# A change to a kernel

A Trainium2 kernel in raw Bass. Each change is traced through the code before it is run; then its result is given, and at the end why.

## The inputs

From the reference program:

~~~python
kernel_name = 'mk_xattn_ffn_d1_seqx_r2_d04c1f'
~~~

The reference program's inputs, by name, type and shape:

~~~text
x: float32 [8, 512, 512]
ctx_1024: float32 [8, 77, 512]
mask_BxSxS2_bk1: bool [8, 512, 77]
L0_xattn_W_merge: float32 [512, 512]
L0_xattn_b_merge: float32 [512]
L0_ffn_sim_matrix: float32 [512, 16]
L0_ffn_gates: float32 [16]
L0_ffn_q_proj: float32 [16, 512, 64]
L0_ffn_k_proj: float32 [16, 512, 64]
L0_ffn_v_proj: float32 [16, 512, 64]
L0_ffn_o_proj: float32 [16, 64, 512]
~~~

## The kernel

This version passes the check below. Parts that the changes do not touch are left out, as marked.

~~~python
from contextlib import ExitStack
import concourse.bass as bass
from concourse import mybir
ALU = mybir.AluOpType
ACT = mybir.ActivationFunctionType
AX = mybir.AxisListType
F32 = mybir.dt.float32
F32R = mybir.dt.float32r
U8 = mybir.dt.uint8
U32 = mybir.dt.uint32
P = 128
NEG_INF = -1.0e9
# ... lines 13 to 44 left out
GATES_1_SLOT, GATES_3_SLOT = 0, 1
ADD_AT = {0: (), 1: (0, 1), 2: (2,), 3: (3,), 4: (4,), 5: (5,), 6: (6,), 7: (7,)}
SUM_SLOT, NORM_SLOT, H_T_SLOT = 2, 4, 6
# ... lines 48 to 54 left out
SCORE_4_SLOT, ATT_4_SLOT = 3, 4
# ... lines 56 to 78 left out
def cross_attention_then_experts_kernel(nc, x, x_t, ctx_in, mask, merge_t, bias, sim, gates, w_qkv, w_o, out):
    B, S, D = x.shape
    C = ctx_in.shape[1]
    E = sim.shape[1]
    DH = w_qkv.shape[2] // E // 3
    TILES = S // P
    KC = D // P
    Q3 = 3 * DH
    PW = 2 * Q3
# ... lines 88 to 91 left out
    N_TILES = B * TILES
# ... lines 93 to 98 left out
    with whole:
# ... lines 100 to 103 left out
        def sem(name):
            return whole.enter_context(nc.semaphore(name))
# ... lines 106 to 137 left out
        neg_half = sb("neg_half", [P, TILES])
        eps = sb("eps", [P, 1])
# ... lines 140 to 143 left out
        room = sb("room", [P, C])
# ... lines 145 to 157 left out
        acc = [sb(f"acc{k}", [P, Q3]) for k in range(2)]
# ... lines 159 to 168 left out
        RW = sb("RW", [P, TILES, E])
# ... lines 170 to 201 left out
        psQ = [ps(f"psQ{k}") for k in range(4)]
# ... lines 203 to 234 left out
        x2_in, st_x2 = sem("x2_in"), sem("st_x2")
        res_in = [sem(f"res_in{p}") for p in range(2)]
        y_out = [sem(f"y_out{p}") for p in range(2)]
        stats_ready = sem("stats_ready")
        pow_done, norm_done = sem("pow_done"), sem("norm_done")
        h_ready = sem("h_ready")
        moved, moved_hi, moved_lo = sem("moved"), sem("moved_hi"), sem("moved_lo")
        qkv_summed, expert_added = sem("qkv_summed"), sem("expert_added")
        nat_ready = sem("nat_ready")
        v_hi, v_lo = sem("v_hi"), sem("v_lo")
        scored, neg_max_ready, exp_done = sem("scored"), sem("neg_max_ready"), sem("exp_done")
        valued, attT_out = sem("valued"), sem("attT_out")
        inv_made, probs_scaled = sem("inv_made"), sem("probs_scaled")
        mix_hi, mix_lo, mix_used = sem("mix_hi"), sem("mix_lo"), sem("mix_used")
        st_gates = sem("st_gates")
        spread_in, last_in = sem("spread_in"), [sem(f"last_in{u}") for u in range(4)]
# ... lines 251 to 257 stand in the diff
        def bodies(eng, body, seqs):
            body(0, True, False)
            body(1, True, True)
            with eng.Fori(0, LOOP) as n:
                for s, per in seqs:
                    s.enter(n, per)
                body(n + 2, True, True)
                for s, per in seqs:
                    s.leave(per, LOOP)
            body(B - 2, True, True)
            body(B - 1, True, True)
            body(B, False, True)
        def is_first(b):
            return isinstance(b, int) and b == 0
        def live(n, limit_n):
            return not isinstance(n, int) or n < limit_n
        def first_tile(b, j):
            return is_first(b) and j == 0
        def is_whole(t1):
            return isinstance(t1, int) and t1 < WHOLE
        def job_lists(k, b, qkv, lead):
            j, g = divmod(k, PAIRS)
            prepare = qkv and live(TILES * b + j + 1, N_TILES)
            cross = qkv and live(TILES * b + j + X1_LEAD, N_TILES)
            own = k >= LEAD
            return j, g, prepare, cross, (qkv if own else lead), (b if own else b - 1)
        def first_col(g):
            return E if g == 0 else 0
        def last_batch(ab):
            return isinstance(ab, int) and ab == B - 1
# ... lines 288 to 296 left out
        def bank_jobs(k, b, qkv, lead):
            j, g, prepare, cross, attn, ab = job_lists(k, b, qkv, lead)
            return (["probs"] * (attn and job(PROBS_T_AT, k, b) is not None)
                    + ["score"] * (is_first(b) and k == SCORE_4_SLOT)
                    + ["sum"] * (prepare and g == SUM_SLOT)
                    + ["score"] * (cross and g == X1_SCORE_SLOT and not first_tile(b, j))
                    + ["h"] * (prepare and g == H_T_SLOT)
                    + ["score"] * (first_tile(b, j) and g == H_T_SLOT)
# ... lines 305 to 307 left out
        def score_bank(i, ab):
            return psQ[0] if i == 3 and last_batch(ab) else psM
        def value_bank(h, ab):
            return psQ[1] if h == 1 and last_batch(ab) else psM
        def project_banks(h, ab):
            return (psQ[2], psQ[3]) if h == 1 and last_batch(ab) else (psO, psM)
# ... lines 314 to 328 left out
        with nc.Block() as block:
            @block.sync
            def _(sp):
# ... lines 332 to 371 left out
                def load_spread(b, h):
# ... lines 373 to 375 left out
                    if not is_first(b) or h:
# ... lines 377 to 387 left out
                def load_resid(b, i):
                    if not is_first(b) or i >= 2:
# ... lines 390 to 418 left out
                def body(b, qkv, lead):
                    for k in range(SLOTS):
                        j, g, prepare, cross, attn, ab = job_lists(k, b, qkv, lead)
                        t = TILES * b + j
                        if cross and g == 0 and not (is_first(b) and j == 0):
# ... lines 424 to 434 left out
                        if prepare and g == SUM_SLOT + 1:
# ... lines 436 to 441 left out
                        if prepare and g == NORM_SLOT + 1 and live(t + 2, N_TILES):
                            load_x2(t + 2)
                        if is_first(b) and qkv and k in WO_LOAD_AT:
# ... lines 445 to 447 left out
                        if is_first(b) and qkv and k == 9:
# ... lines 449 to 469 left out
            def _(pool):
# ... lines 471 to 474 left out
                pool.memset(neg_half[:], -0.5).then_inc(pool_init, 1)
                pool.memset(eps[:], LN_EPS).then_inc(pool_init, 1)
                pool.memset(half_e, -0.5).then_inc(pool_init, 1)
                pool.wait_ge(pool_init, 5)
                def limits(t1, q, p):
                    pool.drain()
                    pool.tensor_scalar(room[:], MASK[:, q, :], -1.0, -3.0e38, ALU.add, ALU.mult)
                    pool.drain()
                    pool.tensor_scalar(limit[p][:], room[:], NEG_INF, None, ALU.add).then_inc(limit_ready, 1)
                def x1_power(t1, p):
                    pool.wait_ge(x1_var_ready, t1 + 1)
                    pool.tensor_tensor(x1_scale[p][:], x1_var[p][:], neg_half[:, 0:1], ALU.pow
                                       ).then_inc(x1_scale_ready, 1)
                def powers(t, p, padded=False):
                    pool.wait_ge(stats_ready, t + 1)
                    if not padded:
                        pool.tensor_tensor(pow_tmp[:, 0:1], mv[:, 1:2], eps[:], ALU.add)
                        pool.tensor_scalar(pow_tmp[:, 1:2], mv[:, 1:2], float(D), None, ALU.mult)
                        pool.drain()
                    pool.tensor_tensor(pow_out[p][:, 0:1], pow_tmp[:, 0:1], neg_half[:, 0:1], ALU.pow
                                       ).then_inc(pow_done, 1)
                    if padded:
                        pool.tensor_scalar(pow_tmp[:, 1:2], mv[:, 1:2], float(D), None, ALU.mult)
                    pool.drain()
                    for _ in range(2):
                        pool.tensor_tensor(pow_tmp[:, 1:2], pow_tmp[:, 1:2], pow_out[p][:, 0:1], ALU.mult)
# ... lines 501 to 503 left out
                    pool.tensor_tensor(pow_out[p][:, 1:2], pow_tmp[:, 1:2], neg_half[:, 0:1], ALU.pow
                                       ).then_inc(norm_done, 1)
                pool.wait_ge(ld_mask, 16)
                for n in range(TILES):
                    if n >= 2:
                        pool.wait_ge(x1_max_ready, n - 1)
                    limits(n, n, n % 2)
                    x1_power(n, n % 2)
                    if n == 1:
                        pool.wait_ge(ld_sim, 16)
                        pool.tensor_tensor(sim_sq, sim_f, sim_f, ALU.mult)
                        for width in (2, 1):
                            pool.drain()
                            last = pool.tensor_tensor(sim_sq[:, 0:width, :], sim_sq[:, 0:width, :],
                                                      sim_sq[:, width:2 * width, :], ALU.add)
# ... lines 519 to 523 left out
                        pool.tensor_tensor(sim_rn, sim_ss, half_e, ALU.pow).then_inc(sim_rooted, 1)
                pool.wait_ge(ld_x[TILES], 32)
                pool.wait_ge(x1_max_ready, TILES - 1)
                limits(TILES, TILES, 0)
                x1_power(TILES, 0)
                powers(0, 0, padded=True)
                pool.memset(causal_f, 0.0).then_inc(pool_init, 1)
                pool.wait_ge(pool_init, 7)
                pool.affine_select(out=causal_f, in_=causal_f, compare_op=ALU.is_ge, fill=CAUSAL_FILL,
                                   base=0, pattern=[[-1, P]], channel_multiplier=1).then_inc(pool_init, 1)
                def body(b, qkv, lead):
                    for k in range(SLOTS):
                        j, g, prepare, cross, attn, ab = job_lists(k, b, qkv, lead)
                        t = TILES * b + j
                        t1, p1 = t + X1_LEAD, (j + 1) % 2
                        if prepare and g == SUM_SLOT:
                            powers(t + 1, (j + 1) % 2, padded=first_tile(b, j))
# ... lines 541 to 552 stand in the diff
                moves = Seq()
                def centre(src, dump, n):
                    act.activation(dump, src, ACT.Copy, scale=-1.0 / D, accum_out=ctx_mean[:, 0:1]).then_inc(ctx_dumped, 1)
                    act.wait_ge(ctx_dumped, n + 1)
                    act.activation(src, src, ACT.Identity, bias=ctx_mean[:, 0:1]).then_inc(centred, 1)
                def copy_whole_ctx():
                    for c in (0, 2):
                        act.wait_ge(moved, moves.step())
                        act.activation(ctx_f[0][:, c:c + 2, 0:C], ctx_bank(psT[moves.bank()]), ACT.Copy
                                       ).then_inc(moved_lo, 1)
                def copy_ctx(chunks=(0, 2), whole=None):
                    for c in chunks:
                        act.wait_ge(moved, moves.step())
                        if whole is not None:
                            act.activation(whole[:, c:c + 2, 0:C], ctx_bank(psT[moves.bank()]), ACT.Copy
                                           ).then_inc(whole_ctx, 1)
                        act.activation(ctxT[:, c:c + 2, 0, 0:C], ctx_bank(psT[moves.bank()]), ACT.Copy
                                       ).then_inc(moved_hi, 1)
                def copy_rows(p):
                    act.wait_ge(moved, moves.step())
                    act.activation(hT[p][0][:], psT[moves.bank()][:], ACT.Copy).then_inc(moved_hi, 1)
                def turned_high(t1, p):
                    act.wait_ge(xt_in, 16 * (t1 - X1_LEAD + 1))
                    act.activation(hT[p][0][:], XT[p][:], ACT.Copy).then_inc(xt_hi, 1)
# ... lines 577 to 580 left out
                def x1_high(t1, q, p, batch):
                    act.wait_ge(x1_inv_ready, t1 + 1)
                    if q == 0 and not is_first(batch):
                        act.wait_ge(G_part, TILES * batch)
                    act.activation(att[0][:, q, 0:C], sc[p][:], ACT.Copy, scale=x1_inv[p][:, 0:1]).then_inc(att_hi, 1)
                def slice_high(t):
                    act.wait_ge(cs_in, 16 * (t + 1))
                    act.activation(cs[0][0:C, :], cs_raw[0:C, :], ACT.Copy).then_inc(cs_hi, 1)
                def w_high(g):
                    act.wait_ge(ld_w[g], 16)
                    act.activation(Wv[0][:, :, w_cols(g)], W_raw[:, :, w_cols(g)], ACT.Copy).then_inc(w_hi, 1)
                def merge_high(n):
                    act.wait_ge(ld_merge[n], 16)
                    act.activation(merge_first[0][n], merge_raw[:, n, :], ACT.Copy).then_inc(merge_hi, 1)
                def G_high(n):
                    act.wait_ge(G_part, TILES * (n + 1))
                    act.activation(G[0][0:C, :], psO[0:C, :], ACT.Copy).then_inc(G_hi, 1)
                def load_spread(b, h):
# ... lines 599 to 601 left out
                    if not is_first(b) or h:
# ... lines 603 to 614 left out
                act.activation(bias_hi, bias_f, ACT.Copy).then_inc(bias_made, 1)
                moves.step()
                x1_exp(0, 0)
                x1_high(0, 0, 0, 0)
# ... lines 619 to 621 left out
                x1_high(1, 1, 1, 0)
# ... lines 623 to 625 left out
                x1_high(2, 2, 0, 0)
# ... lines 627 to 629 left out
                x1_high(3, 3, 1, 0)
                merge_high(3)
                act.wait_ge(ld_gates, 16)
                act.activation(gate_e, gate_e, ACT.Exp, scale=-1.0).then_inc(gate_e_made, 1)
# ... lines 634 to 640 left out
                act.activation(simn[0], sim_f, ACT.Copy).then_inc(sim_hi, 1)
# ... lines 642 to 650 left out
                def body(b, qkv, lead):
                    for k in range(SLOTS):
                        j, g, prepare, cross, attn, ab = job_lists(k, b, qkv, lead)
                        t = TILES * b + j
                        t1, p1, q1 = t + X1_LEAD, (j + 1) % 2, (j + 1) % TILES
                        if qkv and is_first(b) and k == SCORE_4_SLOT:
                            moves.step()
                        if qkv and is_first(b) and k == PAIRS:
                            act.wait_ge(pool_init, 8)
                            act.activation(ident_r[:], ident[:], ACT.Copy).then_inc(const_ready, 1)
                            act.activation(causal_r[:], causal_f, ACT.Copy).then_inc(const_ready, 1)
                        if qkv and is_first(b) and k in WO_AT:
                            n = WO_AT[k]
                            act.wait_ge(ld_wo[2 * n // OC], 16)
                            act.activation(Wo[0][:, n, :], Wo_raw[:, n, :], ACT.Copy).then_inc(wo_hi, 1)
                        if qkv and k == SPREAD_SLOT:
                            load_spread(b, 0)
                        if attn and job(SCALE_AT, k, b) is not None:
                            i = job(SCALE_AT, k, b)
                            rows = probs[i % 2][:, 0:(i + 1) * P]
                            act.wait_ge(inv_made, TILES * ab + i + 1)
                            act.activation(rows, rows, ACT.Copy, scale=p_inv[i % 2][:, 0:1]).then_inc(probs_scaled, 1)
                        if attn and job(PROBS_T_AT, k, b) is not None:
                            i = job(PROBS_T_AT, k, b)
                            act.wait_ge(moved, moves.step())
                            if not is_first(ab) or i >= 2:
                                act.wait_ge(valued, 2 * ab + i // 2)
                            act.activation(keys_of(probsT[i // 2][0], i),
                                           psT[moves.bank()][:, 0:(i + 1) * P].rearrange("p (s l) -> p s l", l=P),
                                           ACT.Copy).then_inc(moved_hi, 1)
                        if cross and g == X1_HIGH_SLOT and not is_whole(t1):
                            turned_high(t1, p1)
                        if prepare and g == SUM_SLOT:
                            moves.step()
                        if cross and g == X1_SCORE_SLOT and not first_tile(b, j):
                            moves.step()
                        if prepare and g == H_T_SLOT:
# ... lines 688 to 693 stand in the diff
                            act.wait_ge(moved, moves.step())
                            if not isinstance(b, int) or bt >= 1:
                                act.wait_ge(scored, TILES * bt)
                                act.wait_ge(valued, 2 * bt)
                            src = psT[moves.bank()][:, 0:2 * P].rearrange("p (a s) -> p a s", a=2)
                            act.activation(qkT[:, :, i * P:(i + 1) * P], src, ACT.Copy).then_inc(moved_hi, 1)
                            act.activation(V[0][:, i, :, :], v_twice(i), ACT.Copy).then_inc(v_hi, 1)
                        if qkv and k in GATES_T_AT:
                            moves.step()
                        if qkv and k == CENTRE_AT and live(b + 2, B):
                            act.wait_ge(ctx_raw_in, 16 * (b + 1))
                            centre(ctx_raw[0:C, :], probs[0][0:C, :], b + 2)
                        if qkv and k in CTX_T_AT and live(b + 2, B):
                            copy_ctx(CTX_T_AT[k])
                        if qkv and k == G_OUT_AT and live(b + 1, B):
                            G_high(b + 1)
                        if attn and job(MIX_AT, k, b) is not None:
                            h, u = job(MIX_AT, k, b)
                            m = 8 * ab + 4 * h + u
                            act.wait_ge(mix_made, m + 1)
                            if not isinstance(m, int) or m >= 2:
                                act.wait_ge(mix_used, m - 1)
                            act.activation(mixedT[0][:, 2 * (u % 2):2 * (u % 2) + 2, :], spread[:, 2 * u:2 * u + 2, :], ACT.Copy
                                           ).then_inc(mix_hi, 1)
                        if attn and job(SCORES_AT, k, b) is not None:
                            i = job(SCORES_AT, k, b)
                            act.wait_ge(neg_max_ready, TILES * ab + i + 1)
                            act.activation(probs[i % 2][:, 0:(i + 1) * P], score_bank(i, ab)[:, 0:(i + 1) * P], ACT.Exp,
                                           bias=neg_mx[i % 2][:, 1:2], scale=HEAD_SCALE,
                                           accum_out=p_sum[i % 2][:]).then_inc(exp_done, 1)
                        if attn and job(VALUES_AT, k, b) is not None:
                            h = job(VALUES_AT, k, b)
                            act.wait_ge(valued, 2 * ab + h + 1)
                            act.activation(attT[:], value_bank(h, ab)[:, 0:2 * P], ACT.Copy).then_inc(attT_out, 1)
                        if qkv and g == GATES_1_SLOT:
# ... lines 729 to 738 stand in the diff
                            x1_high(t1, q1, p1, b + (j + X1_LEAD) // TILES)
                        if qkv and g == SLICE_SLOT and live(t + 2, N_TILES):
                            slice_high(t + 2)
                bodies(act, body, [(moves, MOVES)])
            @block.vector
            def _(dve):
                own, moves, his = Seq(), Seq(), Seq()
                def link(ins):
                    ins.then_inc(own_done, 1)
                    dve.wait_ge(own_done, own.step())
                def lo(dst, cols, dst_hi, view=None):
                    moves.step()
                    bank = psT[moves.bank()]
                    src = bank[:, cols] if view is None else view(bank)
                    dve.wait_ge(moved_hi, his.step())
                    dve.tensor_tensor(dst, src, dst_hi.bitcast(F32), ALU.subtract).then_inc(moved_lo, 1)
                def low_rows(p):
# ... lines 756 to 762 left out
                def x1_moments(t1, p, tile):
# ... lines 764 to 767 left out
                    if not isinstance(t1, int) or t1 >= 2:
                        dve.wait_ge(x1_scale_ready, t1 - 1)
                    dve.tensor_scalar(x1_var[p][:], x1_mv[:, 1:2], LN_EPS, float(D), ALU.add, ALU.mult
                                      ).then_inc(x1_var_ready, 1)
                def x1_limit(t1, p):
                    dve.wait_ge(moved, moves.step())
                    bank = psT[moves.bank()]
                    if is_whole(t1):
                        dve.wait_ge(x1_scale_ready, t1 + 1)
                        dve.wait_ge(limit_ready, t1 + 1)
                        dve.scalar_tensor_tensor(out=sc[p][:], in0=bank[:, 0:C], scalar=x1_scale[p][:, 0:1],
                                                 in1=limit[p][:], op0=ALU.mult, op1=ALU.min).then_inc(moved_lo, 1)
                    else:
                        dve.tensor_copy(sc[p][:], bank[:, CP:CP + C])
                        dve.drain()
                        dve.tensor_tensor(sc[p][:], bank[:, 0:C], sc[p][:], ALU.add).then_inc(moved_lo, 1)
# ... lines 784 to 786 left out
                        dve.scalar_tensor_tensor(out=sc[p][:], in0=sc[p][:], scalar=x1_scale[p][:, 0:1],
                                                 in1=limit[p][:], op0=ALU.mult, op1=ALU.min)
# ... lines 789 to 793 left out
                def x1_low(t1, q, p):
                    dve.wait_ge(att_hi, t1 + 1)
                    dve.scalar_tensor_tensor(out=att[1][:, q, 0:C], in0=sc[p][:], scalar=x1_inv[p][:, 0:1],
                                             in1=att[0][:, q, 0:C].bitcast(F32), op0=ALU.mult, op1=ALU.subtract
                                             ).then_inc(att_lo, 1)
                def slice_low(t):
                    dve.wait_ge(cs_hi, t + 1)
                    dve.tensor_tensor(cs[1][0:C, :], cs_raw[0:C, :], cs[0][0:C, :].bitcast(F32), ALU.subtract
                                      ).then_inc(cs_lo, 1)
                def w_low(g):
                    dve.wait_ge(w_hi, g + 1)
                    cols = w_cols(g)
                    dve.tensor_tensor(Wv[1][:, :, cols], W_raw[:, :, cols], Wv[0][:, :, cols].bitcast(F32),
                                      ALU.subtract).then_inc(w_lo, 1)
# ... lines 808 to 814 left out
                def add_x2(t):
# ... lines 816 to 819 left out
                    dve.tensor_tensor(X2[:], psT[moves.bank()][:], X2[:], ALU.add).then_inc(moved_lo, 1)
                    return n
                def row_stats(n, padded=False):
# ... lines 823 to 826 left out
                    if padded:
                        dve.drain()
                        last = dve.tensor_scalar(pow_tmp[:, 0:1], mv[:, 1:2], LN_EPS, None, ALU.add)
                    last.then_inc(stats_ready, 1)
                def normalise(t, p):
                    dve.wait_ge(pow_done, t + 1)
                    dve.tensor_scalar(H[:], X2[:], mv[:, 0:1], pow_out[p][:, 0:1], ALU.subtract, ALU.mult
                                      ).then_inc(h_ready, 1)
                def read_logits(t, p):
                    dve.wait_ge(norm_done, t + 1)
                    dve.scalar_tensor_tensor(out=logit[:], in0=psQ[0][:, 0:E], scalar=pow_out[p][:, 1:2],
                                             in1=neg_sig[:], op0=ALU.mult, op1=ALU.add)
                    dve.drain()
                def gates_1(t):
                    link(dve.max(top[:], logit[:]))
                    dve.tensor_scalar(gate_bias[:], top[:, 0:1], -1.0, 0.0, ALU.mult, ALU.min).then_inc(gate_in_ready, 1)
                    dve.max_index(top_at[:], top[:], logit[:])
                    link(dve.tensor_scalar(none_open[:], top[:, 0:1], 0.0, -1.0, ALU.is_le, ALU.mult))
                    link(dve.tensor_scalar(spare[:], top_at[:, 0:2], -float(E), none_open[:, 0:1], ALU.add, ALU.mult))
                def gates_3(t, j):
                    dve.wait_ge(gate_exp_ready, t + 1)
                    link(dve.scalar_tensor_tensor(out=weight[:], in0=logit[:], scalar=0.0, in1=gate_exp[:],
                                                  op0=ALU.is_gt, op1=ALU.mult))
                    for n in range(2):
                        link(dve.scalar_tensor_tensor(out=weight[:], in0=rev[:], scalar=spare[:, n:n + 1], in1=weight[:],
                                                      op0=ALU.is_equal, op1=ALU.add))
                    link(dve.tensor_reduce(gate_sum[:], weight[:], AX.X, ALU.add))
                    link(dve.reciprocal(gate_inv[:], gate_sum[:]))
                    dve.tensor_scalar(RW[:, j, :], weight[:], gate_inv[:, 0:1], None, ALU.mult).then_inc(rw_ready, 1)
                def add_experts(b, j, g):
                    n = SLOTS * b + PAIRS * j + g
                    dve.wait_ge(qkv_summed, n + 1)
                    if g == 0:
                        dve.wait_ge(rw_ready, TILES * b + j + 1)
                    for e in range(2):
                        src = psQ[g % 4][:, first_col(g) + e * Q3:first_col(g) + (e + 1) * Q3]
                        w = RW[:, j, 2 * g + e:2 * g + e + 1]
# ... lines 864 to 872 stand in the diff
                dve.memset(cs[0][:].bitcast(F32), 1.0)
                dve.memset(cs[1][:].bitcast(F32), 0.0).then_inc(dve_init, 1)
                dve.wait_ge(pool_init, 5)
                dve.wait_ge(ld_x[0], 16)
                x1_moments(0, 0, x_first[0])
                moves.step()
                moves.step()
                dve.wait_ge(ld_x[1], 16)
                x1_moments(1, 1, x_first[1])
                dve.wait_ge(bias_made, 1)
                dve.tensor_tensor(bias_lo, bias_f, bias_hi.bitcast(F32), ALU.subtract).then_inc(bias_made, 1)
                x1_limit(0, 0)
                dve.wait_ge(ld_x[2], 16)
                x1_moments(2, 0, x_first[2])
                x1_invert(0, 0)
                x1_limit(1, 1)
                x1_low(0, 0, 0)
# ... lines 890 to 907 left out
                link(dve.tensor_scalar(gate_e, gate_e, 1.0, None, ALU.add))
                link(dve.reciprocal(gate_e, gate_e))
                link(dve.tensor_scalar(neg_sig[:], gate_e, -1.0, None, ALU.mult))
                slice_low(0)
                G_low(0)
                dve.wait_ge(sim_rooted, 1)
                for c in range(KC):
                    last = dve.tensor_tensor(sim_f[:, c, :], sim_f[:, c, :], sim_rn, ALU.mult)
                last.then_inc(sim_normed, 1)
                dve.wait_ge(ld_x[TILES], 32)
                x1_moments(TILES, 0, x_first[TILES])
                x2_moved = add_x2(None)
                row_stats(x2_moved, padded=True)
                dve.wait_ge(sim_hi, 1)
                dve.tensor_tensor(simn[1], sim_f, simn[0].bitcast(F32), ALU.subtract).then_inc(sim_lo, 1)
                low_ctx()
                normalise(0, 0)
                w_low(0)
# ... lines 926 to 932 stand in the diff
                        t = TILES * b + j
                        tp = j % 2
                        t1, p1, q1 = t + X1_LEAD, (j + 1) % 2, (j + 1) % TILES
                        if attn and job(INVERT_AT, k, b) is not None:
                            i = job(INVERT_AT, k, b)
                            a = TILES * ab + i
                            dve.wait_ge(exp_done, a + 1)
                            if not isinstance(b, int) or a >= 2:
                                dve.wait_ge(probs_scaled, a - 1)
                            dve.reciprocal(p_inv[i % 2][:], p_sum[i % 2][:]).then_inc(inv_made, 1)
                        if qkv and g == GATES_1_SLOT:
                            dve.wait_ge(qkv_summed, SLOTS * b + k + 1)
                            read_logits(t, tp)
                            gates_1(t)
                        if qkv and g == GATES_3_SLOT:
# ... lines 948 to 957 stand in the diff
                                x1_limit(TILES, 0)
                                w_low(PAIRS - 1)
                            if g == ATT_4_SLOT:
                                x1_invert(TILES, 0)
                                low_rows(1)
                            if g == ATT_4_SLOT + 1:
                                x1_low(TILES, 0, 0)
                            if g == ATT_4_SLOT + 2:
                                dve.wait_ge(x1_in, 32)
                                x1_moments(t1, p1, x_next)
                        if is_first(b) and qkv and k == PAIRS + 1:
                            x1_low(X1_LEAD, 1, 1)
                        if qkv and g == PAIRS - 1:
                            dve.wait_ge(expert_added, 2 * (SLOTS * b + k + 1))
                            qk_of = [a[:, 0:2 * DH].rearrange("p (a d) -> p a d", a=2).unsqueeze(2).broadcast_to(
                                [P, 2, 2, DH]) for a in acc]
                            dve.tensor_tensor(nat[tp][:, 0:4 * DH].rearrange("p (a r d) -> p a r d", a=2, r=2),
                                              qk_of[0], qk_of[1], ALU.add).then_inc(nat_ready, 1)
                            dve.tensor_tensor(nat[tp][:, 4 * DH:5 * DH], acc[0][:, 2 * DH:Q3], acc[1][:, 2 * DH:Q3],
                                              ALU.add).then_inc(nat_ready, 1)
                        if qkv and is_first(b) and k in WO_AT:
# ... lines 979 to 982 left out
                        if attn and job(Y_AT, k, b) is not None:
# ... lines 984 to 988 left out
                                dve.wait_ge(mix_used, 4 * h2 + 4)
                            dve.wait_ge(res_in[i % 2], 16 * (h2 + 1))
                            dve.tensor_tensor(resid[i % 2][:], project_banks(i // 2, ab)[i % 2][:], resid[i % 2][:], ALU.add
                                              ).then_inc(y_ready, 1)
                        if attn and job(SCORES_AT, k, b) is not None:
                            i = job(SCORES_AT, k, b)
                            dve.wait_ge(scored, TILES * ab + i + 1)
                            link(dve.tensor_reduce(neg_mx[i % 2][:, 0:1], score_bank(i, ab)[:, 0:(i + 1) * P], AX.X, ALU.max,
                                                   negate=True))
                            dve.tensor_scalar(neg_mx[i % 2][:, 1:2], neg_mx[i % 2][:, 0:1], HEAD_SCALE, None, ALU.mult
                                              ).then_inc(neg_max_ready, 1)
                        if attn and job(PROBS_T_AT, k, b) is not None:
                            i = job(PROBS_T_AT, k, b)
                            lo(keys_of(probsT[i // 2][1], i), None, keys_of(probsT[i // 2][0], i),
                               lambda bank: bank[:, 0:(i + 1) * P].rearrange("p (s l) -> p s l", l=P))
                        if cross and g == X1_HIGH_SLOT and not is_whole(t1):
# ... lines 1005 to 1010 stand in the diff
                            low_rows((j + 1) % 2)
                        n = tile_copies(k, b, qkv, lead)
                        if n is not None:
                            bt = b - 1 if k <= LATE_QK else b
                            cols = slice(n * P, (n + 1) * P)
                            moves.step()
                            dve.wait_ge(moved_hi, his.step())
                            dve.tensor_tensor(kT_lo[:, cols], psT[moves.bank()][:, P:2 * P],
                                              qkT[:, 1, cols].bitcast(F32), ALU.subtract)
                            dve.tensor_tensor(qkT[DH:P, 0, cols], psT[moves.bank()][DH:P, 0:P],
                                              qkT[DH:P, 0, cols].bitcast(F32), ALU.subtract).then_inc(moved_lo, 1)
                            dve.wait_ge(v_hi, TILES * bt + n + 1)
                            dve.tensor_tensor(V[1][:, n, :, :], v_twice(n), V[0][:, n, :, :].bitcast(F32),
                                              ALU.subtract).then_inc(v_lo, 1)
                        if qkv and k in GATES_T_AT:
                            n = 2 * b + GATES_T_AT[k]
                            dve.wait_ge(moved, moves.step())
                            if not is_first(b) or GATES_T_AT[k]:
# ... lines 1029 to 1037 left out
                            dve.tensor_tensor(mixedT[1][:, 2 * (u % 2):2 * (u % 2) + 2, :], spread[:, 2 * u:2 * u + 2, :],
                                              mixedT[0][:, 2 * (u % 2):2 * (u % 2) + 2, :].bitcast(F32), ALU.subtract
                                              ).then_inc(mix_lo, 1)
                        if attn and job(MIX_AT, k, b) is not None:
                            h, u = job(MIX_AT, k, b)
                            if h == 1 and last_batch(ab):
                                dve.wait_ge(last_in[u], 32)
                            else:
                                dve.wait_ge(spread_in, 32 * (2 * ab + h + 1))
                            dve.wait_ge(attT_out, 2 * ab + h + 1)
                            pair_of = spread[:, 2 * u:2 * u + 2, :]
                            dve.tensor_tensor(pair_of, pair_of, attT[:].unsqueeze(1).broadcast_to([P, 2, 2 * P]), ALU.mult
                                              ).then_inc(mix_made, 1)
                        if prepare and g == SUM_SLOT:
                            row_stats(x2_moved, padded=first_tile(b, j))
                        if cross and g == X1_MOMENTS_SLOT and not first_tile(b, j):
                            dve.wait_ge(x1_in, 32 * (t + 1))
# ... lines 1055 to 1062 stand in the diff
                            slice_low(t + 2)
                bodies(dve, body, [(own, OWN_STEPS), (moves, MOVES), (his, HIS)])
            @block.tensor
            def _(pe):
                moves, his = Seq(), Seq()
                def next_bank(ready, value, has_high=True):
                    n = moves.step()
                    if has_high:
                        his.step()
                    if not isinstance(n, int) or n >= 3:
                        pe.wait_ge(moved_lo, n - 2)
                    pe.wait_ge(ready, value)
                    return psT[moves.bank()]
                def move_rows(tile, ready, value):
                    bank = next_bank(ready, value)
                    for c in range(KC):
                        last = pe.transpose(bank[:, c * P:(c + 1) * P], tile[:, c * P:(c + 1) * P], ident[:])
                    last.then_inc(moved, 1)
                def move_ctx(tile, n, chunks=(0, 2)):
                    for c in chunks:
                        bank = ctx_bank(next_bank(centred, n + 1, has_high=not (isinstance(n, int) and n == 0)))
# ... lines 1084 to 1133 left out
                move_ctx(ctx_first[1], 1)
                move_rows(H, h_ready, 1)
                since_h, since_qk = [0], [0]
                def body(b, qkv, lead):
                    qk_moved = {2: moves.now() - since_qk[0]}
                    probs_moved = {}
                    for k in range(SLOTS):
                        j, g, prepare, cross, attn, ab = job_lists(k, b, qkv, lead)
                        t = TILES * b + j
                        tp = j % 2
                        if qkv:
                            n = SLOTS * b + k
                            if k == 0:
                                pe.wait_ge(moved_lo, moves.now() - since_h[0])
                            elif g == 0:
                                pe.wait_ge(moved_lo, h_moved)
                            if is_first(b) and k == 0:
# ... lines 1151 to 1157 stand in the diff
                                    last = pe.matmul(psQ[g % 4][:, 0:first_col(g) + PW], a[:, c * P:(c + 1) * P],
                                                     w[:, c, E + g * PW - first_col(g):E + (g + 1) * PW],
                                                     start=(c == 0 and m == 0), stop=(c == KC - 1 and m == 2))
                            last.then_inc(qkv_summed, 1)
                        if attn and job(PROBS_T_AT, k, b) is not None:
                            i = job(PROBS_T_AT, k, b)
                            bank = next_bank(probs_scaled, TILES * ab + i + 1)
                            for s in range(i + 1):
                                last = pe.transpose(bank[:, s * P:(s + 1) * P], probs[i % 2][:, s * P:(s + 1) * P],
                                                    ident[:])
                            last.then_inc(moved, 1)
                            probs_moved[i] = moves.now()
                        if qkv and is_first(b) and k == SCORE_4_SLOT:
                            x1_whole_score(TILES)
                        if prepare and g == SUM_SLOT:
                            sum_x2(t + 1, b + (j + 1) // TILES)
                        if cross and g == X1_SCORE_SLOT and not first_tile(b, j):
                            x1_score(t + X1_LEAD, (j + 1) % 2)
                        if prepare and g == H_T_SLOT:
                            move_rows(H, h_ready, t + 2)
                            h_moved, h_count = moves.now(), moves.k
                        if first_tile(b, j) and g == H_T_SLOT:
# ... lines 1180 to 1188 left out
                        if qkv and k in GATES_T_AT:
                            h = GATES_T_AT[k]
                            bank = next_bank(rw_ready, TILES * b + 2 * h + 2, has_high=False)
                            for s in range(2):
                                last = pe.transpose(bank[0:E, place(s)], RW[:, 2 * h + s, :], ident[:])
# ... lines 1194 to 1196 left out
                        if attn and job(SCORES_AT, k, b) is not None:
# ... lines 1198 to 1200 left out
                            elif last_batch(ab) and i == 3:
                                pass
                            elif i % 2 == 1:
                                pe.wait_ge(exp_done, TILES * ab + i)
                            elif i == 2 or not is_first(ab):
                                pe.wait_ge(y_ready, TILES * ab + i)
                            pe.wait_ge(moved_lo, qk_moved[i])
                            if is_first(ab) and i == 0:
# ... lines 1209 to 1233 left out
                        if qkv and k in G_AT and live(b + 1, B):
                            q = G_AT[k]
                            if q == 0 and not is_first(b):
# ... lines 1237 to 1240 left out
                        if attn and job(PROJECT_AT, k, b) is not None:
                            h, u, parts = job(PROJECT_AT, k, b)
                            h2 = 2 * ab + h
                            if u == 0 and parts[0] == 0:
                                pe.wait_ge(wo_lo, OC)
                                pe.wait_ge(attT_out, h2 + 1)
                                if h == 0:
                                    pe.wait_ge(G_lo, min(ab + 2, B) if isinstance(ab, int) else ab + 2)
                                elif not last_batch(ab):
# ... lines 1250 to 1267 left out
def kernel(x, ctx_1024, mask_BxSxS2_bk1, L0_xattn_W_merge, L0_xattn_b_merge, L0_ffn_sim_matrix, L0_ffn_gates,
# ... lines 1269 to 1273 left out
    E, D, DH = L0_ffn_q_proj.shape
# ... lines 1275 to 1277 left out
    qkv = _np.stack([_np.asarray(w) for w in (L0_ffn_q_proj, L0_ffn_k_proj, L0_ffn_v_proj)], 2)
# ... lines 1279 to 1302 left out
~~~

## The check

Each version is built for the chip and then run in the instruction-level simulator with its race detector on. The run must end, and the outputs must be finite and agree with the reference within bounds. A version can fail by a data race, a semaphore race, a deadlock, NaN or inf, wrong values, a read of memory that it has not written, or a refusal by the build. The simulator fills memory that was never written with NaN and refuses most reads of bytes that still belong to an earlier tile.

## Change 1, to the kernel above

~~~diff
--- before.py
+++ after.py
@@ -251,7 +251,7 @@
         mix_made = sem("mix_made")
         even_projected, y_ready = sem("even_projected"), sem("y_ready")
         gate_in_ready, gate_exp_ready, rw_ready = sem("gate_in_ready"), sem("gate_exp_ready"), sem("rw_ready")
-        own_done = sem("own_done")
+        own_done, pair_scaled = sem("own_done"), sem("pair_scaled")
         MOVES, HIS, OWN_STEPS = 24, 14, 4 * (3 + 5) + 4
         LOOP = B - 4
         PLACED = 32
@@ -541,12 +541,9 @@
                         if cross and g == X1_MOMENTS_SLOT:
                             pool.wait_ge(x1_in, 32 * (t1 - X1_LEAD + 1))
                             pool.wait_ge(x1_max_ready, t1 - 1)
-                            if first_tile(b, j):
-                                limits(t1, (j + 1) % TILES, p1)
-                                x1_power(t1, p1)
-                            else:
-                                x1_power(t1, p1)
-                                limits(t1, (j + 1) % TILES, p1)
+                            pool.tensor_tensor(room[:, 0:1], neg_half[:, 0:1], eps[:], ALU.add)
+                            limits(t1, (j + 1) % TILES, p1)
+                            x1_power(t1, p1)
                 bodies(pool, body, [])
             @block.scalar
             def _(act):
@@ -688,6 +685,7 @@
                             copy_rows((j + 1) % 2)
                         if first_tile(b, j) and g == H_T_SLOT:
                             moves.step()
+                            x1_high(TILES, 0, 0, 1)
                         i = tile_copies(k, b, qkv, lead)
                         if i is not None:
                             bt = b - 1 if k <= LATE_QK else b
@@ -729,10 +727,13 @@
                             act.wait_ge(gate_in_ready, t + 1)
                             act.activation(gate_exp[:], logit[:], ACT.Exp, bias=gate_bias[:, 0:1]
                                            ).then_inc(gate_exp_ready, 1)
+                        if first_tile(b, j) and g == GATES_3_SLOT:
+                            act.wait_ge(rw_ready, 1)
+                            for e in range(2):
+                                act.activation(acc[e][:], psQ[0][:, first_col(0) + e * Q3:first_col(0) + (e + 1) * Q3],
+                                               ACT.Copy, scale=RW[:, 0, e:e + 1]).then_inc(pair_scaled, 1)
                         if qkv and is_first(b) and k == SCORE_4_SLOT:
                             x1_exp(TILES, 0)
-                        if qkv and is_first(b) and k == ATT_4_SLOT:
-                            x1_high(TILES, 0, 0, 1)
                         if cross and g == (PAIRS - 1 if first_tile(b, j) else X1_SCORE_SLOT):
                             x1_exp(t1, p1)
                         if cross and g == (PAIRS - 1 if first_tile(b, j) else X1_INV_SLOT):
@@ -864,9 +865,14 @@
                         if g == 0:
                             dve.tensor_scalar(acc[e][:], src, w, None, ALU.mult).then_inc(expert_added, 1)
                         else:
-                            dve.wait_ge(expert_added, 2 * n + e - 1)
+                            onto_scaled = first_tile(b, j) and g == 1
+                            if onto_scaled:
+                                dve.wait_ge(pair_scaled, 2)
+                            else:
+                                dve.wait_ge(expert_added, 2 * n + e - 1)
                             dve.scalar_tensor_tensor(out=acc[e][:], in0=src, scalar=w, in1=acc[e][:],
-                                                     op0=ALU.mult, op1=ALU.add).then_inc(expert_added, 1)
+                                                     op0=ALU.mult, op1=ALU.add
+                                                     ).then_inc(expert_added, 3 if onto_scaled and e == 0 else 1)
                 dve.memset(ctxT[:].bitcast(F32), 0.0)
                 for part in range(2):
                     dve.memset(att[part][:].bitcast(F32), 0.0)
@@ -926,7 +932,6 @@
                 low_rows(0)
                 for g in range(1, 4):
                     w_low(g)
-                slice_low(1)
                 def body(b, qkv, lead):
                     for k in range(SLOTS):
                         j, g, prepare, cross, attn, ab = job_lists(k, b, qkv, lead)
@@ -948,10 +953,15 @@
                             gates_3(t, j)
                         if first_tile(b, j) and g == PAIRS - 1:
                             x1_limit(t1, p1)
+                        if first_tile(b, j) and g < 2:
+                            w_low(g + 4)
+                        if first_tile(b, j) and g == 1:
+                            slice_low(1)
                         for n in ADD_AT[g] if qkv else []:
-                            add_experts(b, j, n)
+                            if not (first_tile(b, j) and n == 0):
+                                add_experts(b, j, n)
                         if first_tile(b, j):
-                            if g < 3:
+                            if g == 2:
                                 w_low(g + 4)
                             if g == SCORE_4_SLOT:
                                 normalise(1, 1)
@@ -1005,6 +1015,8 @@
                             turned_low(t1, p1)
                         if prepare and g == SUM_SLOT:
                             x2_moved = add_x2(t + 1)
+                        if prepare and g == NORM_SLOT and not first_tile(b, j):
+                            normalise(t + 1, 1 - tp)
                         if cross and g == X1_SCORE_SLOT and not first_tile(b, j):
                             x1_limit(t1, p1)
                         if prepare and g == H_T_SLOT and not first_tile(b, j):
@@ -1055,8 +1067,6 @@
                             x1_moments(t1, p1, H[:])
                         if cross and g == (PAIRS - 1 if first_tile(b, j) else X1_INV_SLOT):
                             x1_invert(t1, p1)
-                        if prepare and g == NORM_SLOT and not first_tile(b, j):
-                            normalise(t + 1, 1 - tp)
                         if cross and g == X1_LOW_SLOT and not first_tile(b, j):
                             x1_low(t1, q1, p1)
                         if qkv and g == SLICE_SLOT and live(t + 2, N_TILES):
@@ -1151,7 +1161,9 @@
                                 pe.wait_ge(sim_lo, 1)
                             if is_first(b) and k < PAIRS:
                                 pe.wait_ge(w_lo, k + 1)
-                            if not isinstance(b, int) or n >= 4:
+                            if is_first(b) and k == 4:
+                                pe.wait_ge(pair_scaled, 2)
+                            elif not isinstance(b, int) or n >= 4:
                                 pe.wait_ge(expert_added, 2 * (n - 3))
                             for c in range(KC):
                                 for m, (a, w) in enumerate(products(hT[tp], Wv)):
~~~

### Trace

1. The diff, in order.
   - `pair_scaled` is a new semaphore.
   - Pool: one extra `tensor_tensor` into `room[:, 0:1]`, then `limits` before `x1_power` on every tile.
   - ACT: `x1_high(TILES, 0, 0, 1)` goes from slot 4 to slot 6 of the first tile. In slot 1, two scaled copies go from `psQ[0]` to `acc[0]` and `acc[1]`.
   - DVE: pair 0 of the first tile is dropped, and pair 1 waits on `pair_scaled` and increments by 3, then by 1.
   - DVE: `slice_low(1)` and `w_low(4)`, `w_low(5)` move, and `normalise` moves earlier inside slot 4.
   - PE: at k=4 the wait becomes `pair_scaled >= 2`.

2. Counts of `expert_added`. With pair 0 done by DVE, pairs 0 and 1 left 4. Now pair 1 with e=0 gives 3 and e=1 gives 4.
   - Pair 2 waits for `2 * 2 + 0 - 1` = 3 and then 4, which are exactly the updates that wrote `acc[0]` and `acc[1]`.
   - PE at n=5 waits for 4 (pair 1 has read `psQ[1]`), and at n=6 for 6.
   - Slot 7 waits for 16: 4 plus six pairs of 2 is 16. A middle batch has the old arithmetic, since `first_tile` is false for a register `b`.
   - No remaining wait needs a value of 1 or 2. The count stays in step.

3. Is an increment of 3 allowed on a vector instruction? The Trainium skill's overview lists compute semaphores as incremented by 1 and DMA ones by 16. It shows no refusal of another immediate. This remains a small build risk that the printed lines do not settle.

4. The ACT copies. Who has written `psQ[0]` and `RW[:, 0, :]`? PE's k=0 matmul increments `qkv_summed`, DVE waits for 1, reads the logits, runs `gates_1` and `gates_3`, and writes `RW` with `rw_ready`. ACT waits for `rw_ready >= 1`, so both are complete and the logits read of the bank is over.
   - The bank's next writer is PE at k=4, which waits for both copies. ACT and PE therefore never meet in that bank, and DVE no longer reads it for pair 0.
   - `acc` has no earlier reader. DVE's pair 1 waits for `pair_scaled >= 2` before e=0, which covers both e.
   - The operands are legal: ACT reads PSUM and writes fp32 SBUF, with a [P, 1] scale as other copies use.

5. Can that handshake deadlock? DVE's slot 1 finishes `gates_3` before the pair 1 wait. It needs `gate_exp_ready` from ACT's printed block, which stands before the new copies. ACT's copies need only `rw_ready`, and PE reaches k=3 without `expert_added`. At k=4 PE needs ACT slot 1 and `w_lo >= 5`, and DVE does `w_low(4)` in slot 0. `w_low(5)` comes before pair 1 and needs `w_hi` 6; no printed body line makes `w_high`, and the prologue lines are left out. No cycle shows.

6. `slice_low(1)` in DVE slot 1. The first tile's `sum_x2(1, ...)` is in PE slot 2. DVE reaches the slice before any slot 1 add. Its slot 1 waits need PE only up to k=1, so PE waiting for the slice cannot hold it back. The next one, `slice_low(t + 2)`, keeps the count order 2, 3. The reuse guard for `cs_raw` sits in left-out lines.

7. `x1_high(TILES, ...)` in ACT slot 6. DVE's slot 5 `x1_low(TILES, 0, 0)` waits for `att_hi >= 5`, now after `copy_rows`. Does that close a circle?
   - `copy_rows` needs PE's `move_rows(H, h_ready, 2)` in slot 6. PE gets there with `expert_added` 6 (DVE slot 2) and `h_ready` 2 (DVE slot 3).
   - `x1_high` needs `x1_inv_ready` 5, made at DVE slot 4 before `low_rows(1)`.
   - `low_rows(1)` in DVE slot 4 itself needs ACT's `copy_rows` of slot 6, so DVE could not pass slot 4 without PE slot 6 in the old order either.
   - Only the `x1_high` right behind `copy_rows` is added to the path, and its inputs exist. The order is acyclic.

8. Lifetimes around that delay. `sc[0]` and `x1_inv[0]` are next rewritten for t1=6, in DVE's program after `x1_low(4)`, which waited on `att_hi`. `att[0][:, 0, :]` still waits for `G_part >= 4`. The next increment, `x1_high(5, 1, 1)`, is at k=8 or later, so `att_hi` order stays 5, 6. ACT's `moves` steps are unchanged.

9. Pool. Does the new write to `room[:, 0:1]` overtake an older read of `room` by the last instruction of `limits`? Between two calls in the body lies `powers`, once per tile, with `pool.drain()` in it; before the first body call lies `powers(0, 0, padded=True)`. The drain at the start of `limits` separates the new write from the full write of `room`. `neg_half` and `eps` were initialised and waited on through `pool_init`.
   - The swap leaves `x1_power` after `limits`. `limits` waits for nothing from DVE, and both `limit[p]` and `x1_scale[p]` are guarded by `x1_max_ready >= t1 - 1`.
   - In the whole-tile branch DVE waits for both semaphores. In the other branch the waits are in left-out lines 784 to 786, before an instruction that uses both operands.

10. `normalise(t + 1, 1 - tp)` earlier in slot 4. Its input `X2` and `mv` come from slot 2, and `pow_done >= t + 2` from Pool's slot 2, which needs `stats_ready` of that same DVE slot. Both precede it.
    - It writes `H`, and `x1_moments(t1, p1, H[:])` reads an x1 tile from `H`. If `X1_MOMENTS_SLOT` were 4, the order would flip and the moments would be wrong. The constant is left out.
    - Inside a slot, `x1_limit` stands before `x1_moments` and needs the scale, so the moments lie in a slot before the score slot. The score comes after slot 2's sum in `bank_jobs`. Nothing printed puts the moments in slot 4.
    - If `x1_limit` shares slot 4, `normalise` does not step `moves`, so bank rotation is unaffected. PE's transpose of `H` is slot 6.

11. Weighing. Counts, bank sharing and the moved slots all close. The riskiest new access is ACT's read of `psQ[0]` with its write of `acc`, closed by `act.wait_ge(rw_ready, 1)`, `dve.wait_ge(pair_scaled, 2)` and PE's `pe.wait_ge(pair_scaled, 2)`. Left over are the increment of 3 and the unseen moments slot. The forecast is a pass.

Verdict before the run: it passes the check (chance of passing: 77 in 100).

### Result

The version passed the check.

## Why change 1 passed

A near version failed with a semaphore race:

~~~text
SemaphoreRace: DVE (I-2169) waits for semaphore $187 expert_added >= 2, which can be met by Activation (I-1213) (incremented it to 2) and also by DVE (I-2167) (incremented it to 3): on hardware the wait may pass after either.
~~~

From that version to this one (the hunks that bear on the fault; one other is left out):

~~~diff
--- before.py
+++ after.py
@@ -252,5 +252,5 @@
         even_projected, y_ready = sem("even_projected"), sem("y_ready")
         gate_in_ready, gate_exp_ready, rw_ready = sem("gate_in_ready"), sem("gate_exp_ready"), sem("rw_ready")
-        own_done = sem("own_done")
+        own_done, pair_scaled = sem("own_done"), sem("pair_scaled")
         MOVES, HIS, OWN_STEPS = 24, 14, 4 * (3 + 5) + 4
         LOOP = B - 4
@@ -731,5 +732,5 @@
                             for e in range(2):
                                 act.activation(acc[e][:], psQ[0][:, first_col(0) + e * Q3:first_col(0) + (e + 1) * Q3],
-                                               ACT.Copy, scale=RW[:, 0, e:e + 1]).then_inc(expert_added, 1)
+                                               ACT.Copy, scale=RW[:, 0, e:e + 1]).then_inc(pair_scaled, 1)
                         if qkv and is_first(b) and k == SCORE_4_SLOT:
                             x1_exp(TILES, 0)
@@ -865,7 +866,12 @@
                             dve.tensor_scalar(acc[e][:], src, w, None, ALU.mult).then_inc(expert_added, 1)
                         else:
-                            dve.wait_ge(expert_added, 2 * n + e - 1)
+                            onto_scaled = first_tile(b, j) and g == 1
+                            if onto_scaled:
+                                dve.wait_ge(pair_scaled, 2)
+                            else:
+                                dve.wait_ge(expert_added, 2 * n + e - 1)
                             dve.scalar_tensor_tensor(out=acc[e][:], in0=src, scalar=w, in1=acc[e][:],
-                                                     op0=ALU.mult, op1=ALU.add).then_inc(expert_added, 1)
+                                                     op0=ALU.mult, op1=ALU.add
+                                                     ).then_inc(expert_added, 3 if onto_scaled and e == 0 else 1)
                 dve.memset(ctxT[:].bitcast(F32), 0.0)
                 for part in range(2):
@@ -1156,5 +1162,7 @@
                             if is_first(b) and k < PAIRS:
                                 pe.wait_ge(w_lo, k + 1)
-                            if not isinstance(b, int) or n >= 4:
+                            if is_first(b) and k == 4:
+                                pe.wait_ge(pair_scaled, 2)
+                            elif not isinstance(b, int) or n >= 4:
                                 pe.wait_ge(expert_added, 2 * (n - 3))
                             for c in range(KC):
~~~

The easiest place to break is the join of two engines on `acc`. ACT writes `acc[0]` and `acc[1]`, then DVE adds pair 1 onto them.

In the near version both ACT copies incremented `expert_added`, giving 1 and 2. DVE's first add waited for `2 * n + e - 1` = 1 and its second for 2. The first add could therefore start after ACT's first copy, and its own increment, together with that copy's, could reach 2 while the second copy was still running. The second add would then read `acc[1]` too early. The message names this wait: `expert_added >= 2` can be met by Activation "(incremented it to 2)" and by DVE "(incremented it to 3)". The rule comes from the message: increments by two unordered engines must not both be able to meet one wait.

Here ACT's two copies increment `pair_scaled` instead of `expert_added`. `dve.wait_ge(pair_scaled, 2)` needs both copies, and DVE is the only engine that increments `expert_added`. `3 if onto_scaled and e == 0 else 1` restores the old totals: 3, 4, then 16 by slot 7. PE's `pe.wait_ge(pair_scaled, 2)` at k=4 keeps the next write of `psQ[0]` behind both of ACT's reads. `act.wait_ge(rw_ready, 1)` places those reads after the matmul and after DVE's read of the logits.

The trace in hindsight. The forecast was right. Steps 2 and 4 decided it: the recounted waits and the separate `pair_scaled` handshake. They did not point out that ACT incrementing `expert_added` itself would be ambiguous.

Step 8 is false: "`x1_high(5, 1, 1)`, is at k=8 or later". For the first tile it runs at `PAIRS - 1`, k=7, still after k=6.

Step 10 leaned on `bank_jobs`, whose list orders jobs within one slot, and on the unprinted `X1_MOMENTS_SLOT`. Steps 5, 6, 7 and 9 also rested partly on left-out lines.

The pass settles for the build and simulator the increment of 3 and the earlier `normalise`. How a chip takes them was not run.

To carry over. When part of a counted chain moves to another engine, check whether increments from both engines, not ordered with each other, can add up to one wait. If so, look for a separate semaphore awaited to its full count, and recount every later wait on the old one.
